# A change to a kernel

A Trainium2 kernel in raw Bass. Each change is traced through the code before it is run; then its result is given, and at the end why.

## The inputs

From the reference program:

~~~python
kernel_name = 'mk_perceiver_d1_seqx_r4_2cc050'
~~~

The reference program's inputs, by name, type and shape:

~~~text
x: float32 [128, 32, 256]
ctx_1024: float32 [128, 257, 256]
L0_xattn_w_sim: float32 [768]
L0_xattn_b_sim: float32 [1]
L0_xattn_W_qv: float32 [1024, 256]
L0_xattn_b_qv: float32 [256]
L0_attn_A: float32 [256, 16, 16]
L0_attn_Bp: float32 [256, 16]
L0_attn_Cp: float32 [256, 16]
L0_attn_Dp: float32 [256]
L0_attn_Wg: float32 [256, 256]
L0_attn_bg: float32 [256]
L0_attn_gamma: float32 [256]
L0_attn_beta: float32 [256]
L0_ffn_fast_b: float32 [16, 16]
L0_ffn_w_fc: float32 [1024, 256]
L0_ffn_w_proj: float32 [256, 1024]
L0_ffn_u: float32 [1024, 16]
L0_ffn_v: float32 [16, 256]
L0_ffn_gate: float32 []
~~~

## The kernel

This version passes the check below. Parts that the changes do not touch are left out, as marked.

~~~python
from contextlib import ExitStack
import numpy as np
import concourse.bass as bass
from concourse import mybir
F32 = mybir.dt.float32
F32R = mybir.dt.float32r
ALU = mybir.AluOpType
ACT = mybir.ActivationFunctionType
AX = mybir.AxisListType
P = 128
EPS = 1e-5
def at_least(eng, sem, count):
# ... lines 13 to 19 left out
def perceiver_layer(nc, x, ctx, w_sim, b_sim, W_qv, b_qv, A, Bp, Cp, Dp, Wg, bg, gamma, beta,
                    fast_b, w_fc, w_proj, u, v, gate, out):
    BATCH, L, D = x.shape
    J = ctx.shape[1]
    JT = (J - 1) // P
    KD = D // P
    NB = P // L
    GROUPS = BATCH // NB
    N = A.shape[1]
    HID = w_fc.shape[0]
    MT = HID // P
    RANK = u.shape[1]
    CQ = D // NB
    CH = 4
    TOK = CH * P
    CHUNKS = GROUPS // CH
    LAG = L - 1
    assert (L, NB, KD, JT, J) == (32, 4, 2, 2, 257) and D == W_qv.shape[1]
# ... lines 38 to 44 stand in the diff
    BLOCKS = CQ // 16
    assert PB == L and NB == 4
    def row(vector):
        return vector.rearrange("(a n) -> a n", a=1)
    def by_channel(cols):
        return cols.rearrange("p (c q i) -> p c q i", c=4, q=4)
    def by_place(cols):
        return cols.rearrange("p (q c i) -> p c q i", q=4, c=4)
    def everywhere(vector):
        return bass.AP(tensor=vector.tensor, offset=vector.offset, ap=[[0, P]] + [list(d) for d in vector.ap])
    with ExitStack() as whole:
        def sb(name, shape, dt=F32, scope=whole):
            return scope.enter_context(nc.sbuf_tensor(name, shape, dt))
        def ps(name, scope, shape=(P, 512)):
            return scope.enter_context(nc.psum_tensor(name, list(shape), F32))
        def sem(name):
            return whole.enter_context(nc.semaphore(name))
        resid = sb("resid", [P, GROUPS, D])
        scan_x = sb("scan_x", [P, BATCH, CQ])
# ... lines 64 to 67 left out
        fc_square = sb("fc_square", [P, MT])
        proj_scale_all = sb("proj_scale_all", [P, D])
        proj_scale = sb("proj_scale", [P, KD])
        low_in = sb("low_in", [P, KD, P], F32R)
        low_out = sb("low_out", [P, HID], F32R)
        minus_lo = sb("minus_lo", [P, 1])
        neg_half = sb("neg_half", [P, 4])
        gamma_all = sb("gamma_all", [P, D])
        xn = sb("xn", [P, CH, D])
        bn_y, bn_x = (sb(n, [P, CH, 6]) for n in ("bn_y", "bn_x"))
        mv_y, mv_x = (sb(n, [P, CH, 2]) for n in ("mv_y", "mv_x"))
        ve_y, ve_x = (sb(n, [P, CH]) for n in ("ve_y", "ve_x"))
        rstd_y, rstd_x = (sb(n, [P, CH]) for n in ("rstd_y", "rstd_x"))
        shift_x, neg_mean_x, minus_one = (sb(n, [P, CH]) for n in ("shift_x", "neg_mean_x", "minus_one"))
        shift_y, neg_mean_y = (sb(n, [P, CH]) for n in ("shift_y", "neg_mean_y"))
        y_in = sb("y_in", [P, CH, D])
        ident_made = sem("ident_made")
        scan_loaded = [sem(f"scan_loaded{i}") for i in range(PIECES)]
# ... lines 86 to 92 stand in the diff
        early = whole.enter_context(ExitStack())
        toeplitz = sb("toeplitz", [P, CQ, P], scope=early)
        fc_in = sb("fc_in", [P, MT, D], scope=early)
        proj_in = sb("proj_in", [P, KD, HID], scope=early)
        thresholds = sb("thresholds", [P, 2, MT + KD], scope=early)
        fc_loaded = sem("fc_loaded")
        proj_loaded = sem("proj_loaded")
        sums_done = sem("sums_done")
        scales_done = sem("scales_done")
        thresholds_done = sem("thresholds_done")
        below_done = sem("below_done")
        ternary_done = sem("ternary_done")
        def scales(dve, scale, width, columns, nth):
            dve.wait_ge(sums_done, nth)
            dve.tensor_scalar(scale, scale, 1.0 / width, 1e-5, ALU.mult, ALU.max).then_inc(scales_done, 1)
            dve.wait_ge(scales_done, nth)
            for i, half in enumerate((0.5, -0.5)):
                ins = dve.tensor_scalar(thresholds[:, i, columns], scale, half, None, ALU.mult)
# ... lines 111 to 116 left out
            dve.scalar_tensor_tensor(out=w, in0=w, scalar=thresholds[:, 0, i:i + 1], in1=b,
                                     op0=ALU.is_gt, op1=ALU.subtract).then_inc(ternary_done, 1)
        def scan_load(sp, first_group, groups):
            for q in range(NB):
                rows = gated_dram[bass.ds(first_group * P, groups * P), :]
                src = bass.AP(tensor=rows.tensor, offset=rows.offset + q * CQ,
                              ap=[[D, L], [L * D, groups * NB], [1, CQ]])
                sp.dma_start(scan_x[q * L:(q + 1) * L, bass.ds(first_group * NB, groups * NB), :],
                             src).then_inc(scan_loaded[first_group // 8], 16)
        bn_y_done, mv_y_done, ve_y_done, rstd_y_done = (sem(n) for n in ("bn_y_done", "mv_y_done", "ve_y_done", "rstd_y_done"))
        bn_x_done, mv_x_done, ve_x_done, rstd_x_done = (sem(n) for n in ("bn_x_done", "mv_x_done", "ve_x_done", "rstd_x_done"))
        neg_mean_y_done, neg_mean_x_done = sem("neg_mean_y_done"), sem("neg_mean_x_done")
        shift_y_done = sem("shift_y_done")
        yn_done = sem("yn_done")
        centred = sem("centred")
        shift_x_done = sem("shift_x_done")
        x2_done = sem("x2_done")
        xn_done = sem("xn_done")
# ... lines 135 to 147 stand in the diff
            if CH - 1 in rows:
                ins.then_inc(bn_y_done, 1)
        def y_moments(dve, c):
            dve.wait_ge(bn_y_done, c + 1)
            at_least(dve, centred, min(2 * c, 2))
            at_least(dve, neg_mean_y_done, c - 1)
            for r in range(CH):
                ins = dve.bn_aggr(mv_y[:, r, :], bn_y[:, r, :])
            ins.then_inc(mv_y_done, 1)
            dve.wait_ge(mv_y_done, c + 1)
            at_least(dve, rstd_y_done, c)
            dve.tensor_scalar(ve_y[:, :], mv_y[:, :, 1], EPS, None, ALU.add).then_inc(ve_y_done, 1)
        def centre_first(dve):
            dve.wait_ge(mv_y_done, 1)
            for h in range(2):
                for r in half(h):
                    ins = dve.scalar_tensor_tensor(out=y_in[:, r, :], in0=y_in[:, r, :], scalar=mv_y[:, r, 0:1],
                                                   in1=gamma_all[:, :], op0=ALU.subtract, op1=ALU.mult)
                ins.then_inc(centred, 1)
        def add_first(dve):
            dve.wait_ge(centred, 2)
            dve.wait_ge(rstd_y_done, 1)
            for r in range(CH):
                ins = dve.scalar_tensor_tensor(out=res(0, r), in0=y_in[:, r, :], scalar=rstd_y[:, r:r + 1],
# ... lines 172 to 179 left out
        def norm_y(act, c, h):
            act.wait_ge(shift_y_done, c)
            for r in half(h):
                ins = act.activation(y_of(c)[:, r, :], y_of(c)[:, r, :], ACT.Identity, bias=shift_y[:, r:r + 1],
                                     scale=rstd_y[:, r:r + 1])
            ins.then_inc(yn_done, 1)
        def times_gamma(pool, c, h):
            pool.wait_ge(yn_done, 2 * (c - 1) + h + 1)
            part = y_of(c)[:, h * CH // 2:(h + 1) * CH // 2, :]
            pool.tensor_tensor(part, part, gamma_all[:, :].unsqueeze(1).broadcast_to([P, CH // 2, D]), ALU.mult
                               ).then_inc(centred, 1)
        def add_y(dve, c):
            dve.wait_ge(centred, 2 * c + 2)
            part = resid[:, c * CH:(c + 1) * CH, :]
            dve.tensor_tensor(part, y_of(c)[:, :, :], part, ALU.add).then_inc(x2_done, 1)
        def x_sums(dve, c):
            dve.wait_ge(x2_done, c + 1)
            at_least(dve, mv_x_done, c)
            for r in range(CH):
                ins = dve.bn_stats(bn_x[:, r, :], res(c, r))
            ins.then_inc(bn_x_done, 1)
        def x_moments(dve, c):
# ... lines 202 to 204 left out
            for r in range(CH):
# ... lines 206 to 210 left out
        def norm_first(dve):
            dve.wait_ge(rstd_x_done, 1)
            for r in range(CH):
# ... lines 214 to 216 left out
        def norm_x(act, c, h):
            act.wait_ge(shift_x_done, c)
            act.wait_ge(x_turned, c)
            for r in half(h):
# ... lines 221 to 224 left out
        def deviation_y(pool, c):
# ... lines 226 to 228 left out
            pool.tensor_tensor(rstd_y[:, :], ve_y[:, :], neg_half[:, 0:CH], ALU.pow).then_inc(rstd_y_done, 1)
        def deviation_x(pool, c):
            pool.wait_ge(ve_x_done, c + 1)
            at_least(pool, xn_done, c)
            pool.tensor_tensor(rstd_x[:, :], ve_x[:, :], neg_half[:, 0:CH], ALU.pow).then_inc(rstd_x_done, 1)
# ... lines 234 to 239 left out
        with ExitStack() as one:
# ... lines 241 to 244 left out
            states = below[:, :].rearrange("p (k l n) -> p k l n", k=KD, l=L + 1)
# ... lines 246 to 258 left out
            ctxn = [sb(f"ctxn{p}", [P, NB, JT, D], scope=s1) for p in range(2)]
            ctx_end = [sb(f"ctx_end{p}", [P, D], scope=s1) for p in range(2)]
            ctxT = sb("ctxT", [P, NB, KD, J], scope=s1)
            endsT = sb("endsT", [P, KD, BATCH], scope=s1)
            wqv_raw = scan_x[:, BATCH - 4 * KD * D // CQ:, :].rearrange("p (k i) c -> p k (i c)", k=4 * KD)
            wg_place = scan_x[:, 0:KD * D // CQ, :].rearrange("p (k b) c -> p k (b c)", k=KD)
            bg_raw = scan_x[:, 2 * KD * D // CQ:(2 * KD + 1) * D // CQ, :].rearrange("p b c -> p (b c)")
# ... lines 266 to 269 left out
            w1_all = sb("w1_all", [P, D], scope=s1)
            bqv_all = proj_scale_all
            bg_all = sb("bg_all", [P, D], scope=s1)
            beta_all = sb("beta_all", [P, D], scope=s1)
            w23 = sb("w23", [P, 2, KD], scope=s1)
            bsim_all = sb("bsim_all", [P, 1], scope=s1)
            own_batch = sb("own_batch", [P, NB], scope=s1)
            hc = [sb(f"hc{p}", [P, D], scope=s1) for p in range(2)]
            hc_probT_all = sb("hc_probT", [P, 2, 2, 2, P], scope=s1)
            hc_probT = [hc_probT_all[:, p, :, :, :] for p in range(2)]
            u_parts = hc_probT_all[:, :, :, :, :].rearrange("p a f k t -> p (a f k t)").rearrange(
                "p (m q h r) -> p m q h r", m=MT, q=4, h=2)
            hcwT = sb("hcwT", [P, KD, P], scope=s1)
            on_diagonal = hcwT
            prob = [sb(f"prob{p}", [P, J], scope=s1) for p in range(2)]
            pick = sb("pick", [P, NB], scope=s1)
            hbT = sb("hbT", [P, KD, P], scope=s1)
            hcqT = sb("hcqT", [P, KD, P], scope=s1)
            hc_hi, hc_lo, hcq_hi, hcq_lo = (sb(n, [P, KD, P], F32R, scope=s1) for n in ("hc_hi", "hc_lo", "hcq_hi", "hcq_lo"))
# ... lines 289 to 295 stand in the diff
                      ctxT[:, :, :, :].rearrange("p b k j -> p (b k j)")[:, 0:HALF * 2 * L])
            y_first = ctxn[1][:, :, :, :].rearrange("p b t d -> p (b t d)")
            y_pieces = [y_first.rearrange("p (t c) -> p t c", t=L)] + [
                scan_x[:, (i - 1) * PB:i * PB, :].rearrange("p b c -> p (b c)").rearrange("p (t c) -> p t c", t=L)
                for i in range(1, PIECES)]
            hq = xn[:, 0, :]
            gated = [sb(f"gated{p}", [P, D], scope=s1) for p in range(2)]
            bn1 = sb("bn1", [P, 6], scope=s1)
            mv1 = sb("mv1", [P, 2], scope=s1)
            ve1 = sb("ve1", [P, 1], scope=s1)
            rstd1 = sb("rstd1", [P, 1], scope=s1)
            bn2 = sb("bn2", [P, 6], scope=s1)
            mv2 = sb("mv2", [P, 2], scope=s1)
            ve2 = sb("ve2", [P, 1], scope=s1)
            rstd2 = sb("rstd2", [P, 1], scope=s1)
            nmr2 = sb("nmr2", [P, 1], scope=s1)
            s1_dot = [sb(f"s1_dot{p}", [P, 1], scope=s1) for p in range(2)]
            neg_max = sb("neg_max", [P, 1], scope=s1)
# ... lines 314 to 316 left out
            bestT = sb("bestT", [P, L], scope=s1)
            neg_top = sb("neg_top", [P, 1], scope=s1)
            top_e = sb("top_e", [P, 1], scope=s1)
            top_eT = sb("top_eT", [P, L], scope=s1)
# ... lines 321 to 324 left out
            impulse = sb("impulse_sb", [P, KD, 2 * L], scope=s1)
# ... lines 326 to 394 left out
            gate_in_ready = sem("gate_in_ready")
            tanh_done = sem("tanh_done")
# ... lines 397 to 426 left out
            def placed(half):
                return (half + 1) * NB // 2
            def place(q, h):
                rows = slice(q * L, (q + 1) * L)
                out = toeplitz[rows, :, q * L:(q + 1) * L].rearrange("p (c i) l -> p c i l", c=4)[:, :, 8 * h:8 * h + 8, :]
                src = halves[h][rows, :].rearrange("p (c i l) -> p c i l", c=4, i=8)[:, :, :, 0:L]
                return out, src[:, :, :, ::-1]
            CONSTS = 2
            LATE = 7
            STATE_LOADS = 3
            STATE_COUNTS = {1: (0,), 2: (1, 2), 3: (3, 4)}
            assert GROUPS - 2 + 1 == L - 1
            FIRST = 4
            STATE_STEPS = [STATE_COUNTS.get(i, (i + 1,) if FIRST <= i < GROUPS - 2 else ()) for i in range(GROUPS + 2)]
            def stages(base, k):
                g = base + k
                if isinstance(g, int):
                    return g, g % 2, g < GROUPS, 1 <= g <= GROUPS, g >= 2
                return g, k, True, True, True
            def min_groups(g):
                return min(g, GROUPS) if isinstance(g, int) else g
            def sixteen(base, k, back):
# ... lines 449 to 459 stand in the diff
                def load_x(g):
                    sp.dma_start(resid[:, bass.ds(g, 1), :].rearrange("p a d -> p (a d)"),
                                 x_tok[bass.ds(g * P, P), :]).then_inc(x_loaded[g % AHEAD], 16)
                def load_ctx(g, p):
                    sp.dma_start(ctxn[p][:, :, :, :],
                                 ctx[bass.ds(g * NB, NB), 0:J - 1, :].rearrange("b (q t) d -> q b t d", t=JT)
                                 ).then_inc(ctx_loaded[p], 16)
                def load_end(g, p):
                    rows = ctx[bass.ds(g * NB, NB), J - 1, :]
                    src = bass.AP(tensor=rows.tensor, offset=rows.offset, ap=[[J * D, NB], [0, L], [1, D]])
                    sp.dma_start(ctx_end[p][:, :], src).then_inc(end_loaded[p], 16)
                load_x(0)
                sp.dma_start(w1_all[:, :], everywhere(w_sim[0:D])).then_inc(w1_loaded, 16)
                sp.dma_start(bsim_all[:, :], everywhere(b_sim)).then_inc(w1_loaded, 16)
                load_ctx(0, 0)
                sp.dma_start(ends[:, :], ctx[:, J - 1, :]).then_inc(consts_loaded, 16)
                sp.dma_start(w23[:, :, :], bass.AP(tensor=w_sim.tensor, offset=D, ap=[[1, P], [D, 2], [P, KD]]),
                             allow_slow_non_contiguous=True).then_inc(consts_loaded, 16)
# ... lines 478 to 492 left out
                def step(base, k, _):
# ... lines 494 to 512 left out
                    if has_c:
                        at_least(sp, gated_ready, g - 1)
                        sp.dma_start(gated_dram[bass.ds((g - 2) * P, P), :], gated[p][:, :]
                                     ).then_inc(gated_stored[p], 16)
# ... lines 517 to 520 left out
                def scan_load_pair(base):
                    sp.wait_ge(gated_stored[0], base * 8 - 16)
                    sp.wait_ge(gated_stored[1], base * 8 - 16)
                    scan_load(sp, base - 4, 2)
# ... lines 525 to 532 left out
                def windows_load(q, h):
                    span = 8 * 2 * L - L
                    rows = halves[h][q * L:(q + 1) * L, :].rearrange("p (c w) -> p c w", c=4)
                    src = bass.AP(tensor=impulse_dram.tensor, offset=(q * 16 + 8 * h) * 2 * L,
                                  ap=[[1, L], [CQ * 2 * L, 4], [1, span]])
                    sp.dma_start(rows[:, :, 0:span], src).then_inc(windows_loaded[h], 16)
                sp.wait_ge(state_kept, L - 1)
                sp.dma_start(proj_in[:, :, :], w_proj.rearrange("(k p) h -> p k h", p=P)).then_inc(proj_loaded, 16)
                sp.wait_ge(impulse_ready, 1)
                sp.dma_start(impulse_dram.rearrange("(c p) l -> p c l", p=P), impulse[:, :, :]).then_inc(impulse_stored, 16)
                step(GROUPS - 2, 0, ())
                sp.wait_ge(impulse_stored, 16)
                sp.wait_ge(attended, GROUPS - 1)
                for q in range(NB):
                    windows_load(q, 0)
                scan_load_pair(GROUPS - 2)
                sp.wait_ge(scored, GROUPS)
                for q in range(NB):
                    windows_load(q, 1)
                step(GROUPS - 1, 0, ())
                scan_load_pair(GROUPS)
                step(GROUPS, 0, ())
# ... lines 555 to 573 stand in the diff
                def turn_context(g, p, b):
                    at_least(pe, ctxT_copied, g * 4 + b - 1)
                    for c in range(KD):
                        for t in range(JT):
                            mm = pe.transpose(turn_ps[b % 2][:, (c * JT + t) * P:(c * JT + t + 1) * P],
                                              ctxn[p][:, b, t, c * P:(c + 1) * P], ident[:, :])
                    mm.then_inc(ctx_turned, 1)
                def project(parts, row, first=False, last=False):
                    hi, lo = parts
                    for part, w in ((hi, wqv_hi), (hi, wqv_lo), (lo, wqv_hi)):
                        for c in range(KD):
                            mm = pe.matmul(qv_ps[:, 0:D], part[:, c, :], w[:, row * KD + c, :],
                                           start=(first and part is hi and w is wqv_hi and c == 0),
                                           stop=(last and part is lo and c == KD - 1))
                    return mm
                def step(base, k, _):
                    g, p, has_a, has_b, has_c = stages(base, k)
                    o = 1 - p
# ... lines 592 to 612 left out
                    if has_b:
# ... lines 614 to 624 left out
                        for c in range(KD):
                            mm = pe.matmul(feat_ps[:, 256 + c * NB:256 + (c + 1) * NB], hc[o][:, c * P:(c + 1) * P],
# ... lines 627 to 631 left out
                        for t in range(JT):
                            for b in range(NB):
                                mm = pe.matmul(att_ps[b * L:(b + 1) * L, 0:D], hc_probT[p][:, 1, t, b * L:(b + 1) * L],
# ... lines 635 to 647 left out
                    if has_b:
# ... lines 649 to 664 left out
                        project((hc_hi, hc_lo), 0, first=True)
                    if has_a:
# ... lines 667 to 671 left out
                        for c in range(KD):
                            for b in range(NB):
                                mm = pe.matmul(score_ps[b * L:(b + 1) * L, 0:J], hcwT[:, c, b * L:(b + 1) * L],
# ... lines 675 to 691 left out
                def scan_block(n):
                    i, k = divmod(n, BLOCKS)
                    half = k // 2
                    pe.wait_ge(low_placed, placed(half))
                    pe.wait_ge(high_placed, placed(half))
                    if k == 0:
                        pe.wait_ge(scan_loaded[i], 16 * NB * (5 if i == PIECES - 1 else 4))
# ... lines 699 to 710 left out
                    for t in range(4):
                        for c in range(NB):
                            j = c * 16 + k * 4 + t
                            mm = pe.matmul(ring[n % len(ring)][c * PB:(c + 1) * PB, t * P:(t + 1) * P],
                                           scan_x[:, i * PB:(i + 1) * PB, j], toeplitz[:, j, :], start=True, stop=True)
# ... lines 716 to 726 left out
                def weight_turn(turn):
# ... lines 728 to 731 left out
                    if turn < 4:
                        pe.wait_ge(ternary_done, MT)
                        c, half = divmod(turn, 2)
                        for i in range(BANK):
                            m = half * BANK + i
                            mm = pe.transpose(bank[:, i * P:(i + 1) * P], fc_in[:, m, c * P:(c + 1) * P], ident[:, :])
                    elif turn < 6:
                        pe.wait_ge(u_done, 1)
                        for i in range(BANK):
                            m = (turn - 4) * BANK + i
                            mm = pe.transpose(bank[:, i * P:(i + 1) * P],
                                              u_parts[:, m, :, :, :].rearrange("p q h r -> p (q h r)"), ident[:, :])
                    elif turn < 10:
                        pe.wait_ge(ternary_done, MT + 2 * KD)
                        for i in range(2):
                            m = (turn - 6) * 2 + i
                            for c in range(KD):
                                mm = pe.transpose(bank[:, (i * KD + c) * P:(i * KD + c + 1) * P],
                                                  proj_in[:, c, m * P:(m + 1) * P], ident[:, :])
                    else:
                        pe.wait_ge(ones_made, 1)
                        pe.wait_ge(diagonal_made, 1)
                        for k in range(KD):
                            mm = pe.matmul(bank[:, k * P:(k + 1) * P], ones[:, :], on_diagonal[:, k, :], start=True, stop=True)
# ... lines 756 to 768 stand in the diff
                for n in range(12, 16):
                    scan_block(n)
                for turn in range(6, 11):
                    weight_turn(turn)
            @block.scalar
            def _(act):
                act.wait_ge(w1_loaded, 16 * 2)
                act.copy(w1_ps, w1_all[:, :]).then_inc(w1_placed, 1)
                def place_rows(q, h):
                    act.wait_ge(windows_loaded[h], 16 * NB)
                    act.wait_ge(zeroed, FIRST)
                    act.copy(*place(q, h)).then_inc(low_placed, 1)
                def step(base, k, _):
                    g, p, has_a, has_b, has_c = stages(base, k)
                    o = 1 - p
                    def turned_context(b):
                        at_least(act, ctx_turned, g * 4 + b + 1)
                        act.copy(ctxT[:, b, :, 0:J - 1], turn_ps[b % 2][:, :].rearrange("p (k j) -> p k j", k=KD)
# ... lines 787 to 792 left out
                    if has_a or has_b:
# ... lines 794 to 798 left out
                        first, last = (0 if has_a else 1), (2 if has_b else 1)
                        act.copy(hc_probT[p][:, first:last, :, :],
                                 side_ps[:, first * 256:last * 256].rearrange("p (f k t) -> p f k t", f=last - first, k=2)
                                 ).then_inc(side_copied, 1)
                    if has_a:
# ... lines 804 to 806 left out
                        if isinstance(g, int) and g == 0:
                            act.wait_ge(ends_turned, 1)
                            act.copy(endsT[:, :, :], feat_ps[:, 0:KD * BATCH].rearrange("p (k b) -> p k b", k=KD)
# ... lines 810 to 863 left out
                    if has_c:
                        at_least(act, gate_in_ready, g - 1)
                        at_least(act, gated_ready, g - 2)
                        act.activation(gate_th, gate_in, ACT.Tanh, scale=0.5).then_inc(tanh_done, 1)
# ... lines 868 to 870 left out
                def y_block(n):
                    i, k = divmod(n, BLOCKS)
                    act.wait_ge(scanned, n + 1)
                    if n == 0:
                        act.wait_ge(attended, GROUPS)
                    act.copy(y_pieces[i].rearrange("p t (q i) -> p t q i", q=NB)[:, :, :, k * 4:(k + 1) * 4],
                             ring[n % len(ring)][:, :].rearrange("p (i q t) -> p t q i", i=4, q=NB)
                             ).then_inc(scan_copied, 1)
# ... lines 879 to 888 left out
                def tanh_gate(g):
                    act.wait_ge(gate_in_ready, g + 1)
                    act.wait_ge(gated_ready, g)
                    act.activation(gate_th, gate_in, ACT.Tanh, scale=0.5).then_inc(tanh_done, 1)
                def weight_copy(turn):
                    bank = wturn_ps[turn % 2]
                    act.wait_ge(w_turned, turn + 1)
                    if turn < 4:
                        c, half = divmod(turn, 2)
                        out = fc_T[:, c, half * 512:(half + 1) * 512]
                    elif turn < 6:
                        out = low_out[:, (turn - 4) * 512:(turn - 3) * 512]
                    elif turn < 10:
                        out = proj_T[:, (turn - 6) * 2:(turn - 5) * 2, :].rearrange("p m d -> p (m d)")
                    else:
                        act.wait_ge(bqv_added, GROUPS)
                        out = proj_scale_all[:, :]
                    act.copy(out, bank[:, 0:(D if turn == 10 else 512)]).then_inc(w_copied, 1)
                for g in range(GROUPS + 1):
                    step(g, 0, ())
                for q in range(2):
                    place_rows(q, 1)
                for n in range(4):
                    y_block(n)
                make_z(GROUPS - 1)
# ... lines 914 to 922 stand in the diff
                for n in range(12, 16):
                    y_block(n)
                for turn in range(6, 11):
                    weight_copy(turn)
            @block.gpsimd
            def _(pool):
                pool.memset(ident[:, :], 0.0).then_inc(ident_made, 1)
                pool.memset(neg_half[:, :], -0.5)
                pool.memset(own_batch[:, :], 0.0).then_inc(masks_made, 1)
                pool.wait_ge(ident_made, 1)
                pool.affine_select(out=ident[:, :], in_=ident[:, :], compare_op=ALU.not_equal, fill=1.0, base=0,
                                   pattern=[[-1, P]], channel_multiplier=1).then_inc(ident_made, 1)
                pool.wait_ge(masks_made, 1)
                pool.wait_ge(ident_made, 2)
                for b in range(NB):
                    last = pool.memset(own_batch[b * L:(b + 1) * L, b:b + 1], 1.0)
                last.then_inc(masks_made, 1)
                pool.wait_ge(masks_made, 2)
                def inverse_deviation(dst, src, ready, made, count):
                    at_least(pool, ready, count)
                    pool.tensor_tensor(dst, src, neg_half[:, 0:1], ALU.pow).then_inc(made, 1)
                def state_product(count):
                    at_least(pool, state_kept, count)
                    state = states[:, :, bass.ds(count, 1), :].rearrange("p k a n -> p k (a n)")
# ... lines 947 to 954 left out
                def place_high(q, h):
                    pool.wait_ge(zeroed, FIRST)
                    pool.wait_ge(windows_loaded[h], 16 * NB)
                    pool.tensor_copy(*place(q, h)).then_inc(high_placed, 1)
                    pool.wait_ge(high_placed, 2 * h + q - 1)
                def add_bqv(g):
                    at_least(pool, hc_ready, g + 1)
                    r = resid[:, bass.ds(g, 1), :].rearrange("p a d -> p (a d)")
                    pool.tensor_tensor(r, r, bqv_all[:, :], ALU.add).then_inc(bqv_added, 1)
                def step(base, k, state_steps):
# ... lines 965 to 967 left out
                    if has_a:
# ... lines 969 to 971 left out
                        pool.tensor_copy(ctxT[:, :, :, J - 1],
                                         endsT[:, :, bass.ds(g * NB, NB)].rearrange("p k b -> p b k")
# ... lines 974 to 985 left out
                    if has_c:
                        at_least(pool, z_ready, g - 1)
                        r = resid[:, bass.ds(g - 2, 1), :].rearrange("p a d -> p (a d)")
# ... lines 989 to 993 left out
                    if not inside and g == GROUPS - 2:
                        pool.wait_ge(state_kept, L - 1)
                        w = states[:, :, 0:L, :]
                        pool.tensor_tensor(w, w, c_sb[:, :, :].unsqueeze(2).broadcast_to([P, KD, L, N]), ALU.mult
# ... lines 998 to 1021 left out
                    if g == GROUPS:
                        pool.wait_ge(hcq_lo_ready, g)
                        for q in range(2, NB):
                            place_high(q, 1)
                    if not inside and g < FIRST:
                        part = CQ // FIRST
                        pool.memset(toeplitz[:, g * part:(g + 1) * part, :], 0.0).then_inc(zeroed, 1)
# ... lines 1029 to 1044 left out
                for q in range(4):
                    part = u_parts[:, :, q, :, :]
                    hi = u_hi[:, :, :].bitcast(F32).unsqueeze(2).broadcast_to([P, MT, 2, RANK])
                    if q % 2 == 0:
                        ins = pool.tensor_copy(part, hi)
                    else:
                        ins = pool.tensor_tensor(part, u_scaled[:, :, :].unsqueeze(2).broadcast_to([P, MT, 2, RANK]), hi,
# ... lines 1052 to 1063 left out
            def _(dve):
                def layer_norm1(g, p, count):
# ... lines 1066 to 1069 left out
                    dve.bn_stats(bn1[:, :], resid[:, bass.ds(g, 1), :].rearrange("p a d -> p (a d)")).then_inc(bn1_done, 1)
# ... lines 1071 to 1077 left out
                def normalise1(g, p, count):
# ... lines 1079 to 1082 left out
                    dve.tensor_scalar(hc[p][:, :], resid[:, bass.ds(g, 1), :].rearrange("p a d -> p (a d)"),
# ... lines 1084 to 1088 left out
                    dve.scalar_tensor_tensor(out=dots, in0=hc[p][:, :], scalar=1.0, in1=w1_ps, op0=ALU.mult, op1=ALU.mult,
                                             accum_out=s1_dot[p][:, :]).then_inc(dot_done, 1)
                def state_sum(count):
                    at_least(dve, v_next_ready, count + 1)
                    dve.tensor_reduce(states[:, :, bass.ds(count + 1, 1), :].rearrange("p k a n -> p k (a n)"),
                                      v_next[:, :, :, :], AX.X, ALU.add).then_inc(state_kept, 1)
                def impulse_response():
                    dve.wait_ge(imp_dot, 1)
                    dve.wait_ge(zeroed, 1)
                    dve.tensor_reduce(impulse[:, :, 0:L][:, :, ::-1], states[:, :, 0:L, :], AX.X, ALU.add).then_inc(imp_sum, 1)
# ... lines 1099 to 1102 left out
                    dve.tensor_scalar(impulse[:, :, 0:L], impulse[:, :, 0:L], 0.5, None, ALU.mult).then_inc(impulse_ready, 1)
                def weights(g):
# ... lines 1105 to 1111 left out
                    if g == SCALE_GROUP:
                        scales(dve, fc_scale[:, :], D, slice(0, MT), 1)
# ... lines 1114 to 1129 left out
                def step(base, k, state_steps):
# ... lines 1131 to 1138 left out
                    if has_c:
                        at_least(dve, projected, g - 1)
                        at_least(dve, bqv_added, g - 1)
                        r = resid[:, bass.ds(g - 2, 1), :].rearrange("p a d -> p (a d)")
                        dve.tensor_tensor(r, qv_ps[:, 0:D], r, ALU.add).then_inc(x1_ready, 1)
                        done, before = known(dve, g - 1), known(dve, g - 2)
                        own_waits(dve, ident_made)
                        at_least(dve, x1_ready, done)
# ... lines 1147 to 1149 left out
                        at_least(dve, bn2_done, done)
                        at_least(dve, nmr2_done, before)
                        dve.bn_aggr(mv2[:, :], bn2[:, :]).then_inc(mv2_done, 1)
                        at_least(dve, mv2_done, done)
# ... lines 1154 to 1162 left out
                    if has_b:
# ... lines 1164 to 1166 left out
                        dve.tensor_tensor(hbT[:, :, :].rearrange("p k (b t) -> p (k b) t", b=NB),
                                          hc_probT[o][:, 0, :, :].rearrange("p k (b t) -> p (k b) t", b=NB),
                                          feat_ps[:, 256:256 + KD * NB].unsqueeze(2).broadcast_to([P, KD * NB, L]),
# ... lines 1170 to 1192 left out
                    if has_a:
# ... lines 1194 to 1204 left out
                        dve.transpose(bestT[:, :], best[:, 0:1].broadcast_to([P, L])).then_inc(bestT_ready, 1)
# ... lines 1206 to 1208 left out
                    if g == GROUPS + 1:
# ... lines 1210 to 1212 left out
                        scales(dve, proj_scale[:, :], HID, slice(MT, MT + KD), 2)
                    if has_c:
                        at_least(dve, gate_summed, g - 1)
                        at_least(dve, tanh_done, g - 2)
                        dve.tensor_tensor(gate_in, gate_ps[:, 0:D], bg_all[:, :], ALU.add).then_inc(gate_in_ready, 1)
# ... lines 1218 to 1231 left out
                    if has_c:
                        at_least(dve, tanh_done, g - 1)
                        at_least(dve, gated_stored[p], sixteen(base, k, 4))
                        dve.scalar_tensor_tensor(out=gated[p][:, :], in0=gate_th, scalar=1.0, in1=z[:, :],
                                                 op0=ALU.add, op1=ALU.mult).then_inc(gated_ready, 1)
                    for s in state_steps[1:]:
                        state_sum(s)
                dve.wait_ge(x_loaded[0], 16)
                layer_norm1(0, 0, 0)
                normalise1(0, 0, 0)
                dve.wait_ge(masks_made, 2)
                for g in range(GROUPS + 2):
                    step(g, 0, STATE_STEPS[g])
                for k in range(KD):
                    for h in range(2):
                        part = proj_in[:, k, h * HID // 2:(h + 1) * HID // 2]
                        ternary(dve, part, MT + k, proj_temp, 2, MT + 2 * k + h)
                y_sums(dve, 0, range(CH))
                y_moments(dve, 0)
                centre_first(dve)
# ... lines 1252 to 1259 stand in the diff
            xn_hi, xn_lo = (sb(n, [P, CHUNKS, KD, TOK], F32R, scope=three) for n in ("xn_hi", "xn_lo"))
            lr_hi = sb("lr_hi", [P, TOK], F32R, scope=three)
            lr_parts = sb("lr_parts", [P, 2, TOK], F32R, scope=three)
            SQ = 4
            tiles = scan_x[:, :, :].rearrange("p (i t) q -> p i (t q)", i=BATCH * CQ // TOK)
            sq = [tiles[:, (PIECES - 1) * PB * CQ // TOK + i, :] for i in range(SQ)]
            assert SQ * TOK <= PB * CQ
            relu_sb = sb("relu", [P, 2, TOK], scope=three)
            relu = [relu_sb[:, i, :] for i in range(2)]
            sq_hi = sb("sq_hi", [P, MT, TOK], F32R, scope=three)
            sq_lo = sb("sq_lo", [P, MT, TOK], F32R, scope=three)
            xt_ps = [ps(f"xt_ps{i}", three) for i in range(KD)]
            lr_ps = xt_ps[0]
            fc_ps = [ps(f"fc_ps{i}", three) for i in range(2)]
            proj_ps = [[ps(f"proj_ps{i}{h}", three) for h in range(2)] for i in range(2)]
            out_stored = sem("out_stored")
            xn_hi_done = sem("xn_hi_done")
            xn_lo_done = sem("xn_lo_done")
            lr_summed = sem("lr_summed")
            lr_hi_done = sem("lr_hi_done")
            lr_done = sem("lr_done")
            fc_summed = sem("fc_summed")
            relu_done = sem("relu_done")
            sq_done = sem("sq_done")
            sq_hi_done = sem("sq_hi_done")
            sq_lo_done = sem("sq_lo_done")
            proj_tile = sem("proj_tile")
            last_half = sem("last_half")
            last_lo_done = sem("last_lo_done")
            out_scaled = sem("out_scaled")
            out_ready = sem("out_ready")
            BEHIND = 3
            def has(c, ahead=0):
                return 0 <= c + ahead < CHUNKS
            def tile(c, m):
                return c * MT + m
            block = three.enter_context(nc.Block())
            @block.sync
# ... lines 1298 to 1311 stand in the diff
                                     resid[:, (c - 1) * CH:c * CH, :]).then_inc(out_stored, 16)
                    if c == CHUNKS:
                        for h in range(2):
                            first = (c - 1) * CH + h * CH // 2
                            sp.wait_ge(out_ready, 2 * (c - 1) + h + 1)
                            sp.dma_start(out_tok[first * P:(first + CH // 2) * P, :].rearrange("(r p) d -> p r d", p=P),
                                         resid[:, first:first + CH // 2, :]).then_inc(out_stored, 16)
                sp.wait_ge(out_stored, 16 * (CHUNKS + 1))
            @block.tensor
            def _(pe):
                def turn_in(c):
                    at_least(pe, xn_done, c + 1)
                    at_least(pe, xn_lo_done, c)
                    at_least(pe, lr_done, c)
                    for k in range(KD):
                        for r in range(CH):
                            mm = pe.transpose(xt_ps[k][:, r * P:(r + 1) * P], xn[:, r, k * P:(k + 1) * P], ident[:, :])
                    mm.then_inc(x_turned, 1)
                def low_rank(c):
                    at_least(pe, xn_hi_done, c + 1)
                    at_least(pe, xn_lo_done, c + 1)
                    for k in range(KD):
                        for i, part in enumerate((xn_hi, xn_lo)):
                            mm = pe.matmul(lr_ps[:, :], low_in[:, k, :], part[:, c, k, :], start=(k == 0 and i == 0),
                                           stop=(k == KD - 1 and i == 1))
                    mm.then_inc(lr_summed, 1)
                def hidden(c, m):
                    at_least(pe, sq_done, tile(c, m) - 1)
                    for k in range(KD):
                        for i, part in enumerate((xn_hi, xn_lo)):
                            pe.matmul(fc_ps[m % 2][:, :], fc_T[:, k, m * P:(m + 1) * P], part[:, c, k, :],
# ... lines 1343 to 1347 left out
                def project(c, m):
# ... lines 1349 to 1351 left out
                    for i, part in enumerate((sq_hi, sq_lo)):
                        if i == 1:
                            at_least(pe, sq_lo_done, tile(c, m) + 1)
                        for r in range(CH):
                            mm = pe.matmul(proj_ps[c % 2][r // 2][:, (r % 2) * D:(r % 2 + 1) * D],
                                           part[:, m, r * P:(r + 1) * P], proj_T[:, m, :],
# ... lines 1358 to 1360 left out
                def project_last(c, m):
                    pe.wait_ge(sq_hi_done, tile(c, m) + 1)
                    pe.wait_ge(last_lo_done, 1)
                    for h in range(2):
                        for part in (sq_hi, sq_lo):
                            for r in half(h):
                                mm = pe.matmul(proj_ps[c % 2][h][:, (r % 2) * D:(r % 2 + 1) * D],
                                               part[:, m, r * P:(r + 1) * P], proj_T[:, m, :],
                                               start=False, stop=(part is sq_lo), skip_group_check=True)
# ... lines 1370 to 1453 left out
            def _(dve):
# ... lines 1455 to 1471 left out
                def result(c, h):
                    bank = proj_ps[c % 2][h][:, :].rearrange("p (r d) -> p r d", r=2)
                    part = resid[:, c * CH + 2 * h:c * CH + 2 * h + 2, :]
# ... lines 1475 to 1481 left out
                    dve.tensor_tensor(part, bank, part, ALU.add).then_inc(out_ready, 1)
# ... lines 1483 to 1489 left out
                for c in range(CHUNKS + 1):
                    for m in range(MT):
# ... lines 1492 to 1503 left out
                        if m in (1, 2) and has(c, 2):
                            y_sums(dve, c + 2, half(m - 1))
# ... lines 1506 to 1516 left out
def kernel(**inputs):
# ... lines 1518 to 1521 left out
    for name in _INS:
# ... lines 1523 to 1526 left out
        args.append(nc.dram_tensor(f"in_{name}", a.shape, mybir.dt.from_np(a.dtype), kind="ExternalInput").ap())
    shape = inputs['x'].shape
    args.append(nc.dram_tensor("out_0", shape, F32, kind="ExternalOutput").ap())
# ... lines 1530 to 1532 left out
~~~

## The check

Each version is built for the chip and then run in the instruction-level simulator with its race detector on. The run must end, and the outputs must be finite and agree with the reference within bounds. A version can fail by a data race, a semaphore race, a deadlock, NaN or inf, wrong values, a read of memory that it has not written, or a refusal by the build. The simulator fills memory that was never written with NaN and refuses most reads of bytes that still belong to an earlier tile.

## Change 1, to the kernel above

~~~diff
--- before.py
+++ after.py
@@ -38,7 +38,7 @@
     x_tok = x.rearrange("b t d -> (b t) d")
     out_tok = out.rearrange("b t d -> (b t) d")
     gated_dram = nc.dram_tensor("gated_tokens", [BATCH * L, D], F32, kind="Internal").ap()
-    scan_dram = nc.dram_tensor("scan_tokens", [BATCH * L, D], F32, kind="Internal").ap()
+    scan_dram = nc.dram_tensor("scan_quarters", [BATCH * L, D], F32, kind="Internal").ap()
     impulse_dram = nc.dram_tensor("impulse", [D, 2 * L], F32, kind="Internal").ap()
     PIECES = GROUPS // 8
     PB = BATCH // PIECES
@@ -86,7 +86,7 @@
         gated_stored = [sem(f"gated_stored{p}") for p in range(2)]
         y_loaded = [sem(f"y_loaded{p}") for p in range(2)]
         first_stored = [sem(f"first_stored{h}") for h in range(2)]
-        y_stored = [sem(f"y_stored{i}") for i in range(PIECES)]
+        y_stored = [None] + [sem(f"y_stored{i}") for i in range(1, PIECES)]
         below = sb("below", [P, HID + KD * N])
         y_second = below[:, 0:HID].rearrange("p (r d) -> p r d", r=CH)
         assert CH * D == HID
@@ -135,13 +135,19 @@
         x_turned = sem("x_turned")
         def half(h):
             return range(h * CH // 2, (h + 1) * CH // 2)
+        def y_load(sp, c):
+            piece, part = divmod(c, 2)
+            for r in range(CH):
+                src = bass.AP(tensor=scan_dram.tensor, offset=piece * PB * L * D + (part * TOK + r * P) * CQ,
+                              ap=[[CQ, P], [PB * L * CQ, NB], [1, CQ]])
+                sp.dma_start(y_of(c)[:, r, :].rearrange("p (q d) -> p q d", q=NB), src).then_inc(y_loaded[c % 2], 16)
         def res(c, r):
             return resid[:, bass.ds(c * CH + r, 1), :].rearrange("p a d -> p (a d)")
         def y_of(c):
             return (y_in, y_second)[c % 2]
         def y_sums(dve, c, rows):
             if 0 in rows:
-                dve.wait_ge(y_loaded[c % 2], 16 * (c // 2 + 1))
+                dve.wait_ge(y_loaded[c % 2], 16 * CH * (c // 2 + 1))
             at_least(dve, mv_y_done, c)
             for r in rows:
                 ins = dve.bn_stats(bn_y[:, r, :], y_of(c)[:, r, :])
@@ -289,7 +295,7 @@
             hb_hi, hb_lo, hq_hi, hq_lo = (sb(n, [P, KD, P], F32R, scope=s1) for n in ("hb_hi", "hb_lo", "hq_hi", "hq_lo"))
             z = sb("z", [P, D], scope=s1)
             zT = sb("zT", [P, KD, P], scope=s1)
-            gate_in, dots = (y_in[:, i, :] for i in range(2))
+            gate_in, dots = w1_all[:, :], y_in[:, 1, :]
             fc_temp, proj_temp = xn[:, 3, :], xn[:, 1:3, :].rearrange("p r d -> p (r d)")
             HALF = CQ // 2
             halves = (ctxn[0][:, :, :, :].rearrange("p b t d -> p (b t d)"),
@@ -449,11 +455,14 @@
                 if isinstance(base, int):
                     return 16 * ((base + k - back) // 2 + 1)
                 return base * 8 + 16 * ((k - back) // 2 + 1)
-            def store_piece(sp, i, first, batches, done):
+            def store_half(sp, h):
                 for c in range(NB):
-                    dst = bass.AP(tensor=scan_dram.tensor, offset=(i * PB + first) * L * D + c * CQ,
-                                  ap=[[L * D, batches], [D, L], [1, CQ]])
-                    sp.dma_start(dst, y_pieces[i][c * PB + first:c * PB + first + batches, :, :]).then_inc(done, 16)
+                    rows = slice(c * PB + h * PB // 2, c * PB + (h + 1) * PB // 2)
+                    dst = bass.AP(tensor=scan_dram.tensor, offset=rows.start * L * CQ, ap=[[L * CQ, PB // 2], [1, L * CQ]])
+                    sp.dma_start(dst, y_pieces[0][rows, :, :].rearrange("p t c -> p (t c)")).then_inc(first_stored[h], 16)
+            def store_piece(sp, i):
+                dst = bass.AP(tensor=scan_dram.tensor, offset=i * PB * L * D, ap=[[L * CQ, P], [1, L * CQ]])
+                sp.dma_start(dst, y_pieces[i].rearrange("p t c -> p (t c)")).then_inc(y_stored[i], 16)
             block = one.enter_context(nc.Block())
             @block.sync
             def _(sp):
@@ -555,19 +564,19 @@
                 sp.wait_ge(gated_stored[0], 16 * (GROUPS // 2))
                 scan_load(sp, GROUPS - 2, 1)
                 sp.wait_ge(scan_copied, BLOCKS)
-                store_piece(sp, 0, 0, PB // 2, first_stored[0])
+                store_half(sp, 0)
+                store_half(sp, 1)
+                sp.wait_ge(first_stored[0], 16 * NB)
+                y_load(sp, 0)
                 step(GROUPS + 1, 0, ())
-                sp.wait_ge(first_stored[0], 16 * NB)
-                sp.dma_start(y_in[:, :, :], scan_dram[0:TOK, :].rearrange("(r p) d -> p r d", p=P)).then_inc(y_loaded[0], 16)
-                sp.wait_ge(gated_stored[1], 16 * (GROUPS // 2))
-                scan_load(sp, GROUPS - 1, 1)
-                store_piece(sp, 0, PB // 2, PB // 2, first_stored[1])
-                sp.wait_ge(first_stored[1], 16 * NB)
-                sp.dma_start(y_second[:, :, :], scan_dram[TOK:2 * TOK, :].rearrange("(r p) d -> p r d", p=P)
-                             ).then_inc(y_loaded[1], 16)
                 for i in range(1, PIECES - 1):
                     sp.wait_ge(scan_copied, (i + 1) * BLOCKS)
-                    store_piece(sp, i, 0, PB, y_stored[i])
+                    if i == PIECES - 2:
+                        sp.wait_ge(gated_stored[1], 16 * (GROUPS // 2))
+                        scan_load(sp, GROUPS - 1, 1)
+                        sp.wait_ge(first_stored[1], 16 * NB)
+                        y_load(sp, 1)
+                    store_piece(sp, i)
             @block.tensor
             def _(pe):
                 pe.wait_ge(ident_made, 2)
@@ -756,13 +765,13 @@
                     mm.then_inc(w_turned, 1)
                 for g in range(GROUPS + 1):
                     step(g, 0, ())
-                for n in range(4):
+                for n in range(6):
                     scan_block(n)
                 turn_z(GROUPS - 1)
-                for n in range(4, 6):
+                for n in range(6, 8):
                     scan_block(n)
                 sum_gate(GROUPS - 1)
-                for n in range(6, 12):
+                for n in range(8, 12):
                     scan_block(n)
                 for turn in range(6):
                     weight_turn(turn)
@@ -914,9 +923,10 @@
                 for n in range(4, 6):
                     y_block(n)
                 copy_zT(GROUPS - 1)
-                y_block(6)
+                for n in range(6, 9):
+                    y_block(n)
                 tanh_gate(GROUPS - 1)
-                for n in range(7, 12):
+                for n in range(9, 12):
                     y_block(n)
                 for turn in range(6):
                     weight_copy(turn)
@@ -1252,8 +1262,9 @@
                 add_first(dve)
                 x_sums(dve, 0)
                 x_moments(dve, 0)
+                y_sums(dve, 1, half(0))
                 norm_first(dve)
-                y_sums(dve, 1, range(CH))
+                y_sums(dve, 1, half(1))
                 y_moments(dve, 1)
         early.close()
         with ExitStack() as three:
@@ -1298,14 +1309,13 @@
             def _(sp):
                 def load_y(c):
                     at_least(sp, x2_done, c - 1)
-                    sp.wait_ge(y_stored[c // 2], 16 * NB)
-                    sp.dma_start(y_of(c)[:, :, :], scan_dram[c * TOK:(c + 1) * TOK, :].rearrange("(r p) d -> p r d", p=P)
-                                 ).then_inc(y_loaded[c % 2], 16)
+                    sp.wait_ge(y_stored[c // 2], 16)
+                    y_load(sp, c)
                 for c in range(CHUNKS + 1):
                     if has(c, 2):
                         load_y(c + 2)
                     if c == 0:
-                        store_piece(sp, PIECES - 1, 0, PB, y_stored[PIECES - 1])
+                        store_piece(sp, PIECES - 1)
                     if 1 <= c < CHUNKS:
                         at_least(sp, out_ready, 2 * c)
                         sp.dma_start(out_tok[(c - 1) * TOK:c * TOK, :].rearrange("(r p) d -> p r d", p=P),
~~~

### Trace

1. The hunks in order, with L=32, NB=4, D=256, CQ=64, GROUPS=32 (from the assert), BATCH=128, PIECES=4, PB=32, TOK=512, CHUNKS=8, BLOCKS=4.
 - `scan_dram` gets the name "scan_quarters"; its size is unchanged.
 - `y_stored[0]` becomes `None`.
 - `y_load` is new: four DMAs per chunk into `y_in` or `y_second`, on `y_loaded[c % 2]`. The `y_sums` wait becomes 64 per load.
 - `gate_in` moves from `y_in[:, 0, :]` to `w1_all`; `dots` stays on `y_in[:, 1, :]`.
 - `store_half` and a new `store_piece` write `scan_dram`, on `first_stored[h]` and `y_stored[i]`.
 - The SP tail is reordered: `y_load(0)` comes before `step(GROUPS + 1)`; `scan_load(GROUPS - 1, 1)` and `y_load(1)` come at i=2.
 - PE: scan blocks 4, 5 now precede `turn_z`, and 6, 7 precede `sum_gate`.
 - ACT: `y_block` 7 and 8 now precede `tanh_gate`.
 - DVE: `y_sums(1)` is split around `norm_first`.
 - Block three: `load_y` waits 16 and calls `y_load`; the last store is a single DMA.

2. Does the new DRAM layout agree between store and load? Partition p = q*32+b of `y_pieces[i]` holds 32*64 = 2048 floats. `store_piece` writes it at i*262144 + p*2048, and 128*2048 = 262144 fills a piece exactly. `y_load` reads offset piece*262144 + (part*512 + r*128 + p)*64 + q*65536 + d. For token t = b*32+l of the piece, the stored address is q*65536 + b*2048 + l*64 + d = q*65536 + t*64 + d. The two are equal. Middle trip c=3, r=2: part 1, tokens 768..895, batches 24..27. Last trip c=7, r=3: tokens 896..1023, ending at 262144 within piece 3. The destination "(q d)" column is q*64+d, the channel order of the old layout.

3. `store_half`: for h=1, c=2 the rows are 80..95 and the offset is 80*2048, count 16. Half 0 holds batches 0..15, which are tokens 0..511, precisely chunk 0. Each semaphore gets 4*16 = 64, matching `16 * NB`.

4. Can `y_load(0)` read what `store_half(sp, 1)` is still writing? It reads t < 512 of each quarter, that is q*65536 + [0, 32768). Half 1 writes q*65536 + [32768, 65536). Only the bounding ranges overlap; no byte is shared. Would a detector working by ranges object? The old `store_piece` issued four column-interleaved writes with no wait among them, and that version passed, so disjoint interleaved bytes are accepted.

5. Load counts: c=0 and c=1 wait 64, c=2 and c=3 wait 128, c=7 waits 256. Four DMAs share a semaphore, which is dangerous only when a partial total is awaited. Here the total of all issued so far is awaited, and `load_y(c)` issues after `at_least(sp, x2_done, c - 1)`, so chunk c-2 was consumed before more increments start. That rules out an early pass on mixed completions.

6. `y_stored`: `load_y` runs for c=2..7, hence indices 1..3, never `None`. Each gets one DMA of 16. Piece 3 is stored in block three at c=0 and first wanted by `load_y(6)` at c=4. SP issues the store earlier, so there is no cycle.

7. Early `y_load(0)` writes `y_in`. Who still uses `y_in`? `gate_in` has left. `dots` is written by `normalise1`, whose last group is 31, along with `dot_done`. SP has passed `sp.wait_ge(scan_copied, BLOCKS)`, and `y_block(0)` waits `act.wait_ge(attended, GROUPS)`. Attention of group 31 comes on PE after the pooling of its group, whose weights need the dot. The intermediate waits are left out, but that path by way of the pooling orders the last `dots` write. No dots remain for step 33.

8. `gate_in` on `w1_all`: [P, 256] F32 in the same scope, legal for DVE write and ACT read. The old contents are loaded by DMA, then `act.copy(w1_ps, w1_all[:, :]).then_inc(w1_placed, 1)`. The first gate write is in DVE step 2, after `normalise1` has used `w1_ps`, which needs that copy; the exact wait is in lines 1084 to 1088, left out. Printed code reads weights from `w1_ps` only. Rewrite protection stays: `at_least(dve, tanh_done, g - 2)`.

9. `y_second` is `below[:, 0:1024]`, shared with `states`. `y_load(1)` comes later than its old counterpart, and SP already waited `impulse_ready`, past the reduction of `states`. The source wait `first_stored[1]` at 64 is kept.

10. Could the new SP order deadlock? At i=2 SP wants `scan_copied` 12. PE blocks 8..11 need `scan_loaded[2]` = 16*4*4, already issued by the pairs of groups 16..23. Group 31 feeds only `scan_loaded[3]`: three pairs plus two singles make 5*4*16 = 320, the wait of `scan_block(12)`, after 11. `gated_stored[1]` reaches 256 by the store in step 33, which SP issues before the loop. No cycle there.

11. PE against ACT: PE runs blocks 0..5, `turn_z`, 6, 7, `sum_gate`, 8..11. ACT runs `y_block` 0..3, `make_z`, 4, 5, `copy_zT`, 6, 7, 8, `tanh_gate`, 9..11. `turn_z` needs `make_z`, which sits after copies 0..3. Block 5 needs, supposing a ring of four, copy 1. `sum_gate` needs `copy_zT`, after copy 5; block 7 needs at most copy 3. `y_block(8)` needs block 8, after `sum_gate`, which does not need the tanh. DVE writes `gate_in` with `tanh_done` at 31, already reached. The ring's banks and the waits in lines 699 to 710 are left out, so a bank tied to `gate_ps` cannot be excluded. Printed lines show no cycle.

12. Overwriting `scan_x`: `y_block(4)` writes batches 0..31 after blocks 0..3 have read them, by `act.wait_ge(scanned, n + 1)`. Group 31 lands in batches 124..127, which no y piece uses.

13. DVE split: half 0 waits 64 and `mv_y_done` 1. Half 1 holds row 3 and increments `bn_y_done` to 2, which `y_moments(1)` awaits. VectorE's queue is strict FIFO, and block three already uses such a split with other operations between. The DVE waits for `y_load(1)`, but blocks 8..11 do not wait for this DVE tail. `turn` 0..5 need ternary work that precedes it.

14. End of block one: `y_pieces[0]` lies in scoped `ctxn[1]`. Both `first_stored` totals are awaited by SP, so its readers finish before block three reuses the space. Pieces 1 and 2 lie in `scan_x`, which persists.

15. Weighing: addresses, totals and lifetimes all close. The riskiest new access is the early `y_load(0)` into `y_in`, closed by `act.wait_ge(attended, GROUPS)` behind `scan_copied`, with `gate_in` moved away. The remaining doubt is the unseen ring waits under the new PE order. The forecast is a pass.

Verdict before the run: it passes the check (chance of passing: 82 in 100).

### Result

The version passed the check. It also gave the right result on a Trainium2 chip.

## Why change 1 passed

A near version failed with a data race:

~~~text
RaceCondition: Single-core race (core 0)
WRITE(y_in) without proper synchronization with prior op WRITE(y_in) that updates y_loaded0 to 16, but this WRITE only waited on y_loaded0 >= 0. The prior op is SDMA packets on HWDGE queue of SP (qSPDynamicHW) engines 0,1,2,3,4,5,6,7,8,9,10,11,12,13,14,15 (#235 on engine 0).
Prior Instruction I-444 :  SP DMACopy wait:S[first_stored0]>=64 out=[dt.float32@y_in_set:[[1024, 128], [64, 4], [1, 64]]] in=[dt.float32@scan_quarters_set:[[64, 128], [65536, 4], [1, 64]]] queue=qSPDynamicHW mode=Copy oob_is_err=True cce_op=AluOpType.bypass single_packet=False ant_dge_precooked=True  update:S[y_loaded0]+=16
[cut]
~~~

From that version to this one:

~~~diff
--- before.py
+++ after.py
@@ -296,5 +296,5 @@
             z = sb("z", [P, D], scope=s1)
             zT = sb("zT", [P, KD, P], scope=s1)
-            gate_in, dots = (y_in[:, i, :] for i in range(2))
+            gate_in, dots = w1_all[:, :], y_in[:, 1, :]
             fc_temp, proj_temp = xn[:, 3, :], xn[:, 1:3, :].rearrange("p r d -> p (r d)")
             HALF = CQ // 2
~~~

The riskiest access is the early `y_load(sp, 0)`, now issued before SP's `step(GROUPS + 1, 0, ())`. SP gets there after `scan_copied` 4 and `first_stored[0]` 64. ACT runs `y_block` 0 to 3 before `make_z(GROUPS - 1)`, so group 31's gate sum can still be ahead and nothing makes it wait for the load.

The near version kept `gate_in` on `y_in[:, 0, :]`. The message names I-444, the SP copy into `y_in` with 256 columns per partition (`[64, 4], [1, 64]`) that waits for `first_stored0` 64. A later write of `y_in` waited only for `y_loaded0 >= 0`. It does not name that writer; likely it is DVE's `dve.tensor_tensor(gate_in, gate_ps[:, 0:D], bg_all[:, :], ALU.add)` for group 31.

`gate_in, dots = w1_all[:, :], y_in[:, 1, :]` removes the shared bytes. `dots` may stay: its last write comes before group 31's attention, and `act.wait_ge(attended, GROUPS)` stands before the first y copy.

In the starting kernel the load stood after the last SP step, whose `at_least(sp, gated_ready, g - 1)` reaches 32, past the last gate. The rule comes from the message and the code: a DMA's write and a later engine write of the same bytes need a wait between them.

The trace in hindsight. The forecast was right. Step 7 decided it, with "`gate_in` has left" and the `attended` wait for `dots`; it did not spell out that group 31's gate write can come after the load with no wait between them, which fits the race the near version met. Step 13 is false in part: "`turn` 0..5 need ternary work" holds for turns 0 to 3, while turns 4 and 5 wait for `u_done`. Step 11 rests on "a ring of four", whose length is not printed, and on left-out waits; steps 7 and 8 also lean on left-out waits. The pass settles the doubts about a bank tied to `gate_ps` and about the weights' bytes in `w1_all` for the simulator; the chip run gave the right result.

To carry over. When a DMA load is moved ahead of the last pipeline steps, list every alias of its destination and check for each that its last write and its last read are ordered before the load by a printed wait or data path.
